# A change to a kernel

A Trainium2 kernel in raw Bass. Each change is traced through the code before it is run; then its result is given, and at the end why.

## The kernel

This version passes the check below. Parts that the changes do not touch are left out, as marked.

~~~python
import struct
from contextlib import ExitStack
import concourse.bass as bass
from concourse import mybir
def gnn_program(nc, x, src, dst, src_real, etype, attr, wf, wr, wft, wrt, attnt, w_self, w_neigh, rel_f, rel_b, loop_w,
                bias_f, bias_b, bias_self, wp, wp_b, w_pos, q1, k1, v1, ln1_s, ln1_b, q2, k2, v2, ln2_s, ln2_b,
                inv_w, inv_b, out, layers=4):
    f32, i32 = mybir.dt.float32, mybir.dt.int32
    ALU, ACT, AX = mybir.AluOpType, mybir.ActivationFunctionType, mybir.AxisListType
    P = 128
    N, C = 3125, 256
    NP = x.shape[0]
# ... lines 13 to 16 left out
    G = 4
    R = 4
    T = -(-(EC + NB) // (G * R)) * G * R
    NG = T // G
# ... lines 21 to 38 left out
    KD, KS = 5, 3
# ... lines 40 to 43 left out
    with ctx:
# ... lines 45 to 49 left out
        def sem(name):
            if name not in sems:
                sems[name] = ctx.enter_context(nc.semaphore(name))
            return sems[name]
# ... lines 54 to 56 left out
        def groups(eng, body):
            for n in range(NG):
                body(n, n % R)
        PAIRS = RELS // 2
        def groups_beside(eng, body, unit):
            assert NG == PAIRS * (NB + 1)
# ... lines 63 to 69 left out
        slots_s = sb("slots_s", [P, TP * KS])
        block_d = sb("block_d", [1, T], i32)
        block_s = sb("block_s", [1, T], i32)
        rows = sb("rows", [P, R * G, 264])
# ... lines 74 to 76 left out
        big1 = sb("big1", [P, NB * C])
# ... lines 78 to 116 left out
        table3 = [dram("table3a", [NP, 2 * D]), dram("table3b", [NP, 2 * D])]
# ... lines 118 to 122 left out
        sd_i, ss_i = slots_d[:, :].bitcast(i32), slots_s[:, :].bitcast(i32)
        sd3_i = sd_i.rearrange("p (t w) -> p t w", w=KD)
        ss3_i = ss_i.rearrange("p (t w) -> p t w", w=KS)
        ss3 = slots_s[:, :].rearrange("p (t w) -> p t w", w=KS)
# ... lines 127 to 135 left out
        attr_sb = rows[:, :, :].rearrange("p a b -> p (a b)")[:, 0:2 * EC]
        rec_d = big2[:, 0:EC * KD]
        row_d = big2[:, EC * KD:EC * (KD + 1)].bitcast(i32)
        OWN = EC * (KS + 1)
        tile_block = big1[:, OWN:OWN + T]
        tile_first = big1[0:1, OWN + T:OWN + 2 * T].bitcast(i32)
        iota_t_i = big1[0:32, OWN + 2 * T:OWN + 3 * T].bitcast(i32)
        tile_ge = big1[0:32, OWN + 2 * T:OWN + 3 * T]
        node_sc = big1[:, OWN + 3 * T:OWN + 3 * T + NB * 2 * HEADS].rearrange("p (b w a) -> p b w a", w=2, a=HEADS)
        iota_t = slots_s[0:32, 0:T]
        sc0 = att[:, :, :].rearrange("p a b -> p (a b)")[:, 0:R * G * HEADS].rearrange("p (r w) -> p r w", r=R)
        low = small[:, 236:240]
        ranges = small[:, 240:244]
        shift = small[:, 244:248]
        under = small[:, 248:252]
        eps0 = small[:, 252:256]
        raw0 = small[:, 272:272 + G * HEADS]
        first_src = small[:, 296:297].bitcast(i32)
        first_attr = small[:, 297:299]
        next_i = small[0:P - 1, 300:301].bitcast(i32)
        next_f = small[0:P - 1, 301:302]
        falls = small[:, 302:304]
        msgA = msg[:, :].rearrange("p (r g w) -> p r g w", r=R, g=G)
        res3 = msg[:, 0:R * G * W3].rearrange("p (r g w) -> p r g w", r=R, g=G)
        oneT = msg[:, R * G * W3:R * G * (W3 + P)].rearrange("p (r g w) -> p r g w", r=R, g=G)
        qk3 = big1[:, 0:R * G * D].rearrange("p (r g w) -> p r g w", r=R, g=G)
        rows4 = rows[:, :, :].rearrange("p (r g) w -> p r g w", g=G)
        emb = big2[:, 0:NB * D]
        q_sb = big2[:, NB * D:2 * NB * D]
        tab1 = acc[:, 0:5 * 512]
        tab = big2[:, NB * D:NB * D + 5 * 512]
        tab0 = msg[:, 0:NB * 2 * ROW0]
        xt_all = big1[:, :].rearrange("p (k n) -> p k n", k=2)
        rel_res = [big2[:, i * 512:(i + 1) * 512] for i in range(12)] + [msg[:, i * 512:(i + 1) * 512] for i in range(4)]
        pb_ring = msg[:, 4 * 512:8 * 512].rearrange("p (s w) -> p s w", s=4)
        src_i, dst_i, et_i, part_i = [big2[:, i * EC:(i + 1) * EC].bitcast(i32) for i in range(4)]
        left = big2[:, 4 * EC:4 * EC + SW]
        sort_end = 4 * EC + SW
        def chunk_column(i):
            return big2[:, i * NCH:(i + 1) * NCH]
        head_i, last_i = chunk_column(0).bitcast(i32), chunk_column(1).bitcast(i32)
        pure, mixed, bin_c, upto, look_c, pos_c, junk_c = [chunk_column(i) for i in range(2, 9)]
        single_i = big2[:, 9 * NCH:9 * NCH + NSG].bitcast(i32)
        bin_s, look_s, pos_s, junk_s = [big2[:, 9 * NCH + i * NSG:9 * NCH + (i + 1) * NSG] for i in range(1, 5)]
        eq_c = big1[:, 0:NB * NCH].rearrange("p (s c) -> p s c", s=NB)
        eq_s = big2[:, 9 * NCH + 5 * NSG:9 * NCH + (5 + NB) * NSG].rearrange("p (s c) -> p s c", s=NB)
        ge_s = big2[0:32, 9 * NCH + (5 + NB) * NSG:9 * NCH + (5 + NB) * NSG + T]
        KEPT = 5 * 512
        kept = msg[:, KEPT:KEPT + SORTED]
        singles = msg[:, KEPT + SORTED:KEPT + SORTED + NSG]
        to_c = msg[:, KEPT + SORTED + NSG:KEPT + SORTED + NSG + NCH].bitcast(i32)
        to_s = msg[:, KEPT + SORTED + NSG + NCH:KEPT + SORTED + 2 * NSG + NCH].bitcast(i32)
        codes_t = xs[:, :, :].rearrange("p a b -> p (a b)")[:, 0:-(-T // P) * P].rearrange("p (k n) -> p k n", n=P)
        decoded = [onehot[:, :, :, :].rearrange("p r g n -> p (r g n)")[:, i * T:(i + 1) * T].bitcast(i32) for i in range(2)]
        decoded.append(xts[:, 1:5, :].rearrange("p a b -> p (a b)")[:, 0:T].bitcast(i32))
        WP, WP_POS, LN1_S, LN1_B, LN2_S, LN2_B, EPS5, EPS6 = [cols[:, i:i + 1] for i in range(8)]
        w_loop, loop_bias = xs[:, 0:2, :], xs[0:1, 2, :]
        w_p = wring[:, 0, :, 0:D]
        w_qkv = {"e3a": wring[:, 1, 0, 0:3 * D], "e3b": wring[:, 1, 1, 0:3 * D]}
        w_inv = wring[:, 0, 0, D:D + C]
        inv_bias = wring[:, 0, 1, D:D + C]
        ln1_scale, ln1_bias = bias[:, 0, 0:D], bias[:, 0, D:2 * D]
        ln_cols = {"e3a": (LN1_S, LN1_B), "e3b": (LN2_S, LN2_B)}
        projtab = big2[:, 0:2 * 5 * 512].rearrange("p (s j w) -> p s j w", s=2, j=5)
        def bc(ap, shape):
            return ap.to_broadcast(shape)
        STAGES, AGAIN = ["e0", "e1", "e2f", "e2b", "e3a", "e3b"], "e0x"
        turn = {s: n for n, s in enumerate(STAGES)} | {AGAIN: 0}
        groups0 = {s: NG * n for s, n in turn.items()}
        by_tile = dict.fromkeys(["e3a", "e3b"], G)
        SUMS = ADDS = dict.fromkeys(turn, 1) | {"e2b": 2} | by_tile
        sums0 = {s: sum(NG * SUMS[x] for x in STAGES[:n]) for s, n in turn.items()}
        adds0 = {s: sum(NG * ADDS[x] for x in STAGES[:n]) for s, n in turn.items()}
        onehots0 = {s: NG * (n - 1) for s, n in turn.items() if n > 0}
        def of(s, name):
            return name + "_again" if s == AGAIN else name
        def gathered(s, n, h):
            return 16 * G * (NG // R) * turn[s] + (16 * G // R) * (n - h) + 16 * G
        def gather_loop(pool, s, table, width, slots, words, word, free):
            for n in range(NG):
                h = n % R
                free(n, h)
                pool.nop(nofuse=True)
                for k in range(G):
                    j = h * G + k
                    at = (n * G + k) * words + word
                    nc.gpsimd.indirect_dma_start(
# ... lines 223 to 228 stand in the diff
            def free(n, h):
                if s == "e0":
                    after(pool, f"records_loaded{h}", (16 * G // R) * (n - h) + 16 * G)
                after(pool, of(s, "e0_ms"), n - R + 1)
            return free
        def rows_weighted(pool, s):
            return lambda n, h: after(pool, "att_res", NG * ATTENTIONS.index(s) + n - R + 1 if n >= R else 0)
        def one_hot(dve, s, slots, words, n, h):
            loc = slots[:, bass.ds(n * (G * words), G * words)].rearrange("p (t w) -> p t w", w=words)[:, :, 2:3]
            nc.vector.tensor_tensor(onehot[:, h, :, :], bc(here[s].unsqueeze(1), [P, G, P]),
                                    bc(loc, [P, G, P]), ALU.is_equal).then_inc(sem(of(s, "tile_onehot")), 1)
        def tile_blocks(block, n, engine):
            _, numbers = nc.values_load_multi_w_load_instructions(
                block[0:1, bass.ds(n * G, G)], engines=(engine,), min_val=0, max_val=NB - 1,
                skip_runtime_bounds_check_because="a count of blocks, cut off at NB - 1 when it was made")
            return numbers
        def summed(s, n):
            return sums0[s] + SUMS[s] * (n + 1)
        def sum_of(s, n, k, width):
            if s in ("e0", AGAIN):
                return ps[:, G * (n % 2) + k, 0:width]
            if s == "e2b":
                return ps[:, (2 * n + k // 2) % 3 * 2 + k % 2, 0:width]
            if s in ATTENTIONS:
                return ps[:, 4 + k, 0:width]
            at = k % 2 * 256
            return ps[:, n % 2 * 2 + k // 2, at:at + width]
        def adder(dve, s, block, n, width, before=None):
            of_tile = tile_blocks(block, n, mybir.EngineType.DVE)
            sums, adds = G // SUMS[s], G // ADDS[s]
            def add(k):
                b = of_tile[k]
                if k % sums == 0:
                    after(dve, of(s, "group_sum"), sums0[s] + SUMS[s] * n + k // sums + 1)
                if before is None:
                    dve.drain()
                else:
                    before(k)
                added = nc.vector.tensor_tensor(acc[:, bass.ds(b * width, width)], acc[:, bass.ds(b * width, width)],
                                                sum_of(s, n, k, width), ALU.add)
                if k % adds == adds - 1:
                    added.then_inc(sem(of(s, "group_added")), 1)
                return added
            return add
        def add_group(dve, s, block, n, width):
            add = adder(dve, s, block, n, width)
            for k in range(G):
                add(k)
        def sum_group(pe, s, n, h, width, rhs):
            sums, adds = G // SUMS[s], G // ADDS[s]
            for k in range(G):
                if k % adds == 0:
                    if s == "e2b":
                        after(pe, "group_added", adds0[s] + max(2 * n + k // 2 - 2, 0))
                    elif s in ATTENTIONS:
                        after(pe, "group_added", adds0[s] + max(n * G + k - G + 1, 0))
                    else:
                        after(pe, of(s, "group_added"), adds0[s] + max(n - 1, 0))
                last = nc.tensor.matmul(sum_of(s, n, k, width), onehot[:, h, k, :], rhs(k), start=True, stop=True)
                if k % sums == sums - 1:
                    last.then_inc(sem(of(s, "group_sum")), 1)
        def sum_pe(pe, s, width, loop=groups):
            def body(n, h):
                after(pe, "tile_onehot", onehots0[s] + n + 1)
                after(pe, f"rows_ready{h}", gathered(s, n, h))
                sum_group(pe, s, n, h, width, lambda k: rows[:, h * G + k, 0:width])
            loop(pe, body)
        AHEAD = 2
        def next_one_hot(dve, s, slots, words, n):
            if n < NG:
                after(dve, "group_sum", summed(s, n - R) if n >= R else 0)
                one_hot(dve, s, slots, words, n, n % R)
        def sum_dve(dve, s, slots, words, block, width, loop=groups):
            for n in range(AHEAD):
                next_one_hot(dve, s, slots, words, n)
            def body(n, h):
                next_one_hot(dve, s, slots, words, n + AHEAD)
                add_group(dve, s, block, n, width)
            loop(dve, body)
        DENSE = {"d0": (x_sb, 256, 2 * ROW0), "d1": (x_sb, 256, 512)}
        first = {s: NB * n for n, s in enumerate(DENSE)}
# ... lines 310 to 313 left out
        def dense_act(act, s):
            src_sb, width, _ = DENSE[s]
            def stage_block(it, j):
                nc.scalar.activation(xs[:, j, 0:width], src_sb[:, bass.ds((5 * it + j) * width, width)],
                                     ACT.Copy).then_inc(sem("block_xs"), 1)
            def body(it, more=True):
                for j in range(5):
                    after(act, "block_out", first[s] + 5 * it + j - 4)
                    after(act, "block_tr", first[s] + 5 * it + j + 1)
                    nc.scalar.activation(xts[:, j, 0:width], ps[:, j % 2, 0:width], ACT.Copy)\
# ... lines 324 to 326 left out
                if s == "d0":
                    for j in range(5):
                        after(act, "block_out", first[s] + 5 * it + j + 1)
                        nc.scalar.activation(
                            node_sc[:, bass.ds(5 * it + j, 1), :, :].rearrange("p b w a -> p (b w) a"),
                            ps[:, 2 + j, 0:2 * ROW0].rearrange("p (w c) -> p w c", w=2)[:, :, F0:ROW0], ACT.Copy)\
                            .then_inc(sem("d0_sc"), 1)
                        nc.scalar.activation(tab0[:, bass.ds((5 * it + j) * (2 * ROW0), 2 * ROW0)], ps[:, 2 + j, 0:2 * ROW0],
# ... lines 335 to 342 left out
        def dense_pe(pe, s, weights):
            _, width, wide = DENSE[s]
            kin = width // P
# ... lines 346 to 364 left out
        def table_store(sp, s, table, width, tab, whole):
            def body(it):
                after(sp, "block_ev", first[s] + 5 * it + 5)
                rows_of = tab[:, bass.ds(it * (5 * width), 5 * width)] if whole else tab[:, 0:5 * width]
                sp.dma_start(table[bass.ds(it * (5 * P), 5 * P), :].rearrange("(j p) w -> p j w", p=P),
                             rows_of.rearrange("p (j w) -> p j w", w=width)).then_inc(sem("table_stored"), 16)
            blocks(sp, body)
        TABLE_STORED = {s: 16 * (NB // 5) * (n + 1) for n, s in enumerate(["d0", "t2", "t3"])}
# ... lines 373 to 387 left out
        def count_bin(dve, b):
            kbf, *_ = scratch_gd
# ... lines 390 to 393 left out
        def rank_bin(dve, b, steps):
            kbf, mask, scan, rank = scratch_gd
            nc.vector.tensor_scalar(mask, kbf, iota[:, bass.ds(b, 1)], 0.0, ALU.is_equal, ALU.add,
                                    accum_out=cnt[:, bass.ds(b, 1)]).then_inc(steps, 1)
# ... lines 398 to 400 left out
            nc.vector.scalar_tensor_tensor(scan, scan, base[:, bass.ds(b, 1)], mask, ALU.add, ALU.mult).then_inc(steps, 1)
# ... lines 402 to 405 left out
        def whole_tiles(dve, tot, width, ti, tf, link):
            p = tot.shape[0]
            link(nc.vector.tensor_scalar(tf[0:p, 0:width], tot, float(P - 1), None, ALU.add))
            link(nc.vector.tensor_copy(ti[0:p, 0:width], tf[0:p, 0:width]))
            link(nc.vector.tensor_scalar(ti[0:p, 0:width], ti[0:p, 0:width], 7, None, ALU.logical_shift_right))
            link(nc.vector.tensor_copy(tf[0:p, 0:width], ti[0:p, 0:width]))
# ... lines 412 to 491 left out
        def count_codes(dve, bins, eq, counts, width, link):
            link(nc.vector.tensor_tensor(eq, bc(iota[:, 0:NB].unsqueeze(2), [P, NB, width]),
                                         bc(bins.unsqueeze(1), [P, NB, width]), ALU.is_equal))
# ... lines 495 to 513 left out
        def code_rows(dve, bins, eq, table, before, look, pos, junk, to, width, link):
            link(nc.vector.tensor_tensor(eq, eq, bc(table[:, 0:NB].unsqueeze(2), [P, NB, width]), ALU.mult))
# ... lines 516 to 538 left out
        def scatter(pool):
            for c in range(EC):
# ... lines 541 to 543 left out
                nc.gpsimd.indirect_dma_start(
                    out=recs_d[:, :], out_offset=bass.IndirectOffsetOnAxis(ap=row_d[:, c:c + 1], axis=0),
                    in_=rec_d[:, c * KD:(c + 1) * KD], in_offset=None,
# ... lines 547 to 549 left out
        def place_codes(pool):
            single_rows = codes.rearrange("r (w a) -> (r w) a", a=1)
            for i in range(NCH + NSG):
# ... lines 553 to 560 left out
                nc.gpsimd.indirect_dma_start(
                    out=rows_out[:, :], out_offset=bass.IndirectOffsetOnAxis(ap=at, axis=0), in_=what, in_offset=None,
# ... lines 563 to 584 left out
        def e0_act(act, s):
            def reverse(n, h):
                after(act, of(s, "e0_ms"), n - R + 1)
                after(act, of(s, f"rows_ready{h}"), gathered(s, n, h))
                for k in range(G):
                    last = nc.scalar.activation(lin0[:, h, k, :], rows4[:, h, k, ROW0:2 * ROW0], ACT.Copy,
                                                scale=slots_d[:, bass.ds(n * (G * KD) + (k * KD + 4), 1)])
# ... lines 592 to 615 left out
        def e0_dve(dve, s):
# ... lines 617 to 623 left out
            def step(n, h):
# ... lines 625 to 630 left out
                rec = slots_d[:, bass.ds(n * (G * KD), G * KD)].rearrange("p (t w) -> p t w", w=KD)
# ... lines 632 to 637 left out
                if s == "e0":
                    nc.vector.tensor_tensor(rec[:, :, 2], rec[:, :, 2], tile_block[:, bass.ds(n * G, G)], ALU.subtract)
# ... lines 640 to 657 left out
            def finish():
                weighted(NG - 1, (NG - 1) % R)
                add_group(dve, s, block_d, NG - 2, W0D)
                add_group(dve, s, block_d, NG - 1, W0D)
                dve.wait_ge(sem(of(s, "group_added")), NG)
            return step, finish
        CHUNKS = [(0, 2), (2, 5), (5, 10), (10, 15), (15, 20), (20, 25)]
        CHUNK_OF = [c for c, (a, b) in enumerate(CHUNKS) for _ in range(a, b)]
        STARTS = {a: c for c, (a, b) in enumerate(CHUNKS)}
        LASTS = {b - 1: c for c, (a, b) in enumerate(CHUNKS)}
# ... lines 668 to 677 left out
        def slots_after(lag):
# ... lines 679 to 681 left out
            return {step: m for m, step in enumerate(steps)}
# ... lines 683 to 692 left out
        def first_norm_dve(dve, o0, den, link):
            for c, (a, b) in enumerate(CHUNKS):
# ... lines 695 to 734 left out
        def top_rows_act(act):
# ... lines 736 to 740 left out
            for c, (a, b) in enumerate(CHUNKS):
# ... lines 742 to 773 left out
        MOMENTS = {"t0": moments_in(moments), "t1": moments_in(moments), "t2": moments_in(moments), "t3": moments_in(moments), "t4": moments_in(moments), "t5": moments_in(big1)}
        def stats_block(s, m, src):
            stat6, _, _, _, _ = MOMENTS[s]
            return done(nc.vector.bn_stats(stat6[:, m, :], src))
        def mean_block(dve, s, m, stats):
            stat6, mean_var, _, _, _ = MOMENTS[s]
            after(dve, "vector", stats)
            nc.vector.bn_aggr(mean_var[:, m, :], stat6[:, m, :]).then_inc(sem(tr(s, "mean")), 1)
        def root_chunk(act, s, c, eps):
            a, b = CHUNKS[c]
            _, mean_var, std, _, _ = MOMENTS[s]
            after(act, tr(s, "mean"), per_norm(s, b))
            nc.scalar.activation(std[:, a:b], mean_var[:, a:b, 1], ACT.Sqrt, bias=eps).then_inc(sem(tr(s, "root")), 1)
        def scale_chunk(dve, s, c):
            a, b = CHUNKS[c]
            _, mean_var, std, rstd, shifted = MOMENTS[s]
# ... lines 790 to 793 left out
        def norm_block(act, s, m, dst, src):
            _, _, _, rstd, shifted = MOMENTS[s]
# ... lines 796 to 802 left out
        def kv_of(m):
            return big1[:, m * 2 * D:(m + 1) * 2 * D]
# ... lines 805 to 906 left out
        def groups_then(eng, body, unit):
# ... lines 908 to 912 left out
            for n0 in range(ahead, NG - R, R):
                for h in range(R):
                    body(n0 + h, h)
            for n in range(NG - R, NG):
# ... lines 917 to 1097 left out
                nc.scalar.activation(x_of(m), ps[:, Y_BANK[m % 4], 0:C], ACT.Copy).then_inc(sem("t5_x"), 1)
# ... lines 1099 to 1129 left out
        def att_groups(eng, step):
            for n in range(R):
                step(n, n, NG - n)
            for n0 in range(R, NG - R, R):
                for h in range(R):
                    step(n0 + h, h, NG)
            for n in range(NG - R, NG):
                step(n, n % R, NG - n)
        def att_act(act, s):
            start = NG * ATTENTIONS.index(s)
# ... lines 1140 to 1155 left out
        def att_pe(pe, s):
            start = NG * ATTENTIONS.index(s)
# ... lines 1158 to 1163 left out
            def queries(n, h):
# ... lines 1165 to 1167 left out
                for k in range(G):
                    b = of_tile[k]
                    last = nc.tensor.matmul(ps[:, 2 + h % 2, k * D:(k + 1) * D], oneT[:, h, k, :],
                                            q_sb[:, bass.ds(b * D, D)], start=True, stop=True)
                last.then_inc(sem("att_q"), 1)
            def sums(n, h):
                after(pe, "att_res", start + n + 1)
# ... lines 1175 to 1186 left out
            sums(NG - 2, (NG - 2) % R)
            sums(NG - 1, (NG - 1) % R)
        def att_dve(dve, s):
            start = NG * ATTENTIONS.index(s)
            def one_before(n, k):
                after(dve, "group_added", adds0[s] + n * G + k)
            def step(n, h, left):
# ... lines 1194 to 1208 left out
                if left > 2:
                    after(dve, "group_sum", summed(s, n + 2 - R) if n + 2 >= R else 0)
                    one_hot(dve, s, slots_s, KS, n + 2, (h + 2) % R)
# ... lines 1212 to 1215 left out
            def weighted(n, h):
                after(dve, "att_p", start + n + 1)
                nc.vector.tensor_tensor(
                    res3[:, h, :, 0:D].rearrange("p g (a d) -> p g a d", d=HD),
                    rows4[:, h, :, D:2 * D].rearrange("p g (a d) -> p g a d", d=HD),
                    bc(res3[:, h, :, D:W3].unsqueeze(3), [P, G, H3, HD]), ALU.mult).then_inc(sem("att_res"), 1)
            one_hot(dve, s, slots_s, KS, 0, 0)
            one_hot(dve, s, slots_s, KS, 1, 1)
            att_groups(dve, step)
            weighted(NG - 1, (NG - 1) % R)
            add_group(dve, s, block_s, NG - 2, W3)
            add_group(dve, s, block_s, NG - 1, W3)
        block_ = ctx.enter_context(nc.Block())
        @block_.sync
        def _(sp):
# ... lines 1231 to 1263 left out
            def records_load(n, h):
                after(sp, f"records_loaded{h}", (16 * G // R) * (n - h))
                _, starts = nc.values_load_multi_w_load_instructions(
                    tile_first[0:1, bass.ds(n * G, G)], engines=(mybir.EngineType.SP,), min_val=0, max_val=OFF + (T - 1) * P,
                    skip_runtime_bounds_check_because="128 * tile, less what blocks before fell short, or OFF more")
                for k in range(G):
                    sp.dma_start(slots_d[:, bass.ds((n * G + k) * KD, KD)], recs_d[bass.ds(starts[k], P), :])\
# ... lines 1271 to 1282 left out
            if layers > 2:
                weight(bias[:, 1, :], bias_f.rearrange("(a n) -> a n", a=1).partition_broadcast(P), "pf_bias")
                rk = rel_f.rearrange("r (k p) c -> r k p c", p=P)
                def w_load(q, s):
                    for k in range(2):
                        for r in range(2):
                            sp.dma_start(wring[:, s, k, r * C:(r + 1) * C],
                                         rk[bass.ds(q * 2 + r, 1), k, :, :].rearrange("a p c -> p (a c)"))\
# ... lines 1291 to 1293 left out
                def pairs(q, s, more):
                    for g in range(NB // 5):
                        after(sp, "pf_ev", NB * q + 5 * g + 5)
                        for r in range(2):
                            sp.dma_start(table2f[bass.ds((q * 2 + r) * NP + g * 5 * P, 5 * P), :]
# ... lines 1299 to 1324 left out
                def pb_store(m, q):
                    after(sp, "pb_ev", m * PAIRS + q + 1)
                    sp.dma_start(table2b.rearrange("(r n) c -> n r c", n=NP)[bass.ds(m * P, P), 2 * q:2 * q + 2, :],
# ... lines 1328 to 1333 left out
            if layers > 3:
# ... lines 1335 to 1340 left out
                    weight(w_p[:, k, :], wp[k * P:(k + 1) * P, :], "w_loaded")
                for s, qkv in (("e3a", (q1, k1, v1)), ("e3b", (q2, k2, v2))):
                    for i, w in enumerate(qkv):
                        weight(w_qkv[s][:, i * D:(i + 1) * D], w, "w_loaded")
                weight(w_inv, inv_w, "w_loaded")
                row("w_loaded", inv_bias, inv_b)
                row("w_loaded", ln1_scale, ln1_s)
                row("w_loaded", ln1_bias, ln1_b)
                for dst_ap, src_ap in ((WP, wp_b), (WP_POS, w_pos), (LN1_S, ln1_s), (LN1_B, ln1_b), (LN2_S, ln2_s), (LN2_B, ln2_b)):
                    column("w_loaded", dst_ap, src_ap)
                def table_rows(s, table):
                    for c in range(NB // 5):
                        after(sp, tr(s, "tabled"), per_block(s, 5 * c + 5))
                        sp.dma_start(table[5 * c * P:(5 * c + 5) * P, :].rearrange("(j p) w -> p j w", p=P),
                                     big1[:, 5 * c * 2 * D:(5 * c + 5) * 2 * D].rearrange("p (j w) -> p j w", w=2 * D))\
                            .then_inc(sem("table_stored"), 16)
                table_rows("t2", table3[0])
                table_rows("t3", table3[1])
                full = N // P
                for c in range(NB // 5):
                    after(sp, tr("t5", "normed"), per_norm("t5", 5 * c + 5))
                    last = min(5 * c + 5, full)
                    sp.dma_start(out[5 * c * P:last * P, :].rearrange("(b p) c -> p b c", p=P), x3[:, 5 * c:last, :])\
                        .then_inc(sem("out_stored"), 16)
                sp.dma_start(out[full * P:N, :], x_sb[0:N - full * P, full * C:(full + 1) * C]).then_inc(sem("out_stored"), 16)
                sp.wait_ge(sem("out_stored"), 16 * (NB // 5 + 1))
        @block_.gpsimd
        def _(pool):
            pool.iota(iota_i[:, :], [[1, P]], base=0, channel_multiplier=0).then_inc(sem("iota"), 1)
            pool.iota(iota_t_i, [[1, T]], base=0, channel_multiplier=0).then_inc(sem("iota"), 1)
            pool.memset(ident[:, :], 0.0).then_inc(sem("consts"), 1)
            pool.memset(tri[:, :], 1.0).then_inc(sem("consts"), 1)
            pool.memset(ones[:, :], 1.0).then_inc(sem("consts"), 1)
            pool.memset(slots_d[:, :], 0.0).then_inc(sem("consts"), 1)
            pool.wait_ge(sem("consts"), 4)
            pool.affine_select(out=ident[:, :], in_=ident[:, :], compare_op=ALU.not_equal, fill=1.0, base=0,
                               pattern=[[-1, P]], channel_multiplier=1).then_inc(sem("consts"), 1)
            pool.affine_select(out=tri[:, :], in_=tri[:, :], compare_op=ALU.is_gt, fill=0.0, base=0,
                               pattern=[[1, P]], channel_multiplier=-1).then_inc(sem("consts"), 1)
            pool.memset(sd3[:, :, 2:3], -1.0).then_inc(sem("fill"), 1)
            pool.memset(slots_s[:, 0:T], NO_EDGE).then_inc(sem("fill"), 1)
            pool.wait_ge(sem("gd_known"), 1)
            scattering = nc.gpsimd.value_load(unsorted[0:1, 0:1])
            with pool.If(scattering != 0):
                pool.wait_ge(sem("gd_rows"), 1)
                pool.wait_ge(sem("gd_filled"), 32)
                scatter(pool)
                for h in range(2):
                    pool.wait_ge(sem(f"gd_placed{h}"), 16 * SC_EDGES * (EC // SC_EDGES // 2))
            pool.sem_inc(sem("gd_scattered"), 1)
            pool.wait_ge(sem("attr_ranged"), 1)
            pool.wait_ge(sem("table_stored"), TABLE_STORED["d0"])
            gather_loop(pool, "e0", table0, 2 * ROW0, sd_i, KD, 0, rows_scored(pool, "e0"))
            pool.wait_ge(sem("e0_known"), 1)
            once_more = nc.gpsimd.value_load(again[0:1, 0:1])
            with pool.If(once_more != 0):
                gather_loop(pool, AGAIN, table0, 2 * ROW0, sd_i, KD, 0, rows_scored(pool, AGAIN))
            if layers > 1:
                pool.wait_ge(sem("e0_done"), 1)
                pool.iota(to_c, [[P, NCH]], base=TRASH_C // CHUNK, channel_multiplier=1).then_inc(sem("gs_trash"), 1)
                pool.iota(to_s, [[P, NSG]], base=TRASH_S, channel_multiplier=1).then_inc(sem("gs_trash"), 1)
                for h in range(2):
                    pool.wait_ge(sem(f"top_stored{h}"), TOP_STORED[h])
                gather_loop(pool, "e1", table1, C, sd_i, KD, 0, rows_summed(pool, "e1"))
                pool.wait_ge(sem("gs_filled"), 16)
                pool.wait_ge(sem("gs_rows"), 2)
                pool.nop(nofuse=True)
                place_codes(pool)
            if layers > 2:
                for s in range(2):
                    pool.wait_ge(sem(f"pf_stored{s}"), 32 * PAIRS * (NB // 5) // 2)
                gather_loop(pool, "e2f", table2f, C, sd_i, KD, 1, rows_summed(pool, "e2f"))
                for s in range(4):
                    pool.wait_ge(sem(f"pb_stored{s}"), 16 * PAIRS * NB // 4)
                pool.wait_ge(sem("gs_decoded"), 3)
                gather_loop(pool, "e2b", table2b, C, ss_i, KS, 1, rows_summed(pool, "e2b"))
            if layers > 3:
                clear_sums(pool, "t2_x")
                pool.wait_ge(sem("table_stored"), TABLE_STORED["t2"])
                gather_loop(pool, "e3a", table3[0], 2 * D, ss_i, KS, 0, rows_weighted(pool, "e3a"))
# ... lines 1421 to 1426 stand in the diff
            for k in range(2):
                nc.scalar.activation(wring[:, 0, k, F0:ROW0], ps[:, 2, k * HEADS:(k + 1) * HEADS], ACT.Copy)
                last = nc.scalar.activation(wring[:, 0, k, ROW0 + F0:2 * ROW0], ps[:, 2, (2 + k) * HEADS:(3 + k) * HEADS], ACT.Copy)
            last.then_inc(sem("w0_done"), 1)
            act.wait_ge(sem("x_loaded"), 16)
            dense_act(act, "d0")
            e0_act(act, "e0")
            act.wait_ge(sem("e0_known"), 1)
            once_more = nc.scalar.value_load(again[0:1, 0:1])
            with act.If(once_more != 0):
                e0_act(act, AGAIN)
            act.wait_ge(sem("e0_under"), 1)
            nc.scalar.activation(eps0, under, ACT.Exp).then_inc(sem("e0_eps"), 1)
            if layers > 1:
                top_rows_act(act)
            if layers > 2:
                relate_act(act)
                def pb_xt(m, q):
                    if q == PAIRS // 2:
                        after(act, "pb_mm", m * PAIRS)
                        nc.scalar.activation(xts[:, 0, :].rearrange("p (k n) -> p k n", k=2), xt_all[:, :, bass.ds(m * P, P)],
                                             ACT.Copy).then_inc(sem("pb_xt"), 1)
                groups_beside(act, lambda n, h: None, pb_xt)
                act.wait_ge(sem("loop_loaded"), 16 * 3)
                nc.scalar.activation(w_loop, w_loop, ACT.Copy, scale=2.0).then_inc(sem("loop_twice"), 1)
                for m in range(NB):
                    self_act(act, m)
            if layers > 3:
                act.wait_ge(sem("w_loaded"), W_LOADED["t2"])
                act.wait_ge(sem("cols_ready"), 1)
                enter_act(act)
                att_act(act, "e3a")
                between_act(act)
                att_act(act, "e3b")
                leave_act(act)
        @block_.vector
        def _(dve):
            dve.wait_ge(sem("iota"), 2)
            link(nc.vector.tensor_copy(iota[:, :], iota_i[:, :]))
            dve.wait_ge(sem("consts"), 6)
            nc.vector.memset(EPS5, 1e-5)
            nc.vector.memset(EPS6, 1e-6)
            sort_keys(dve, link)
            dve.wait_ge(sem("fill"), 2)
            dve.wait_ge(sem("first_edge"), 32)
            link(nc.vector.tensor_copy(sd3_i[:, :, 0:1], bc(first_src.unsqueeze(1), [P, TP, 1])))
            link(nc.vector.tensor_copy(sd3[:, :, 3:5], bc(first_attr.unsqueeze(1), [P, TP, 2])))
            dve.sem_inc(sem("fill_edge"), 1)
            kbf = scratch_gd[0]
            link(nc.vector.memset(falls[:, :], 0.0))
            link(nc.vector.tensor_scalar(next_i, next_i, 7, None, ALU.logical_shift_right))
            link(nc.vector.tensor_copy(next_f, next_i))
            link(nc.vector.tensor_tensor(falls[0:P - 1, 1:2], kbf[0:P - 1, EC - 1:EC], next_f, ALU.is_gt))
            link(nc.vector.tensor_tensor(prod[:, 0:EC - 1], kbf[:, 0:EC - 1], kbf[:, 1:EC], ALU.is_gt))
            link(nc.vector.tensor_reduce(falls[:, 0:1], prod[:, 0:EC - 1], AX.X, ALU.max))
            link(nc.vector.tensor_tensor(falls[:, 0:1], falls[:, 0:1], falls[:, 1:2], ALU.add))
            for b in range(BINS):
                count_bin(dve, b)
            dve.wait_ge(sem("gd_count"), BINS)
            dve.wait_ge(sem("gs_filled"), 16)
            link(nc.vector.tensor_copy(iota_t, iota_t_i))
            sort_tiles(dve, link)
            both = attr_sb.rearrange("p (f w) -> p w f", w=2)
            link(nc.vector.tensor_reduce(small[:, 0:2], both, AX.X, ALU.max))
            link(nc.vector.tensor_reduce(small[:, 2:4], both, AX.X, ALU.min))
            dve.sem_inc(sem("attr_ranged"), 1)
            dve.wait_ge(sem("sort_blocks"), 1)
            link(nc.vector.tensor_copy(unsorted[:, 0:1], ps[0:1, 0, FALLS:FALLS + 1]))
            link(nc.vector.tensor_scalar(in_order[:, 0:1], ps[0:1, 0, FALLS:FALLS + 1], 0.0, None, ALU.is_equal))
            first_f = rows[0:1, :, :].rearrange("p a b -> p (a b)")[:, 2 * EC:2 * EC + T]
            for half in range(2):
                link(nc.vector.tensor_scalar(first_f[:, half * (T // 2):(half + 1) * (T // 2)], ps[0:1, 6 + half, 0:T // 2],
                                             float(-OFF), in_order[:, 0:1], ALU.add, ALU.mult))
            link(nc.vector.scalar_tensor_tensor(first_f, iota_t[0:1, :], float(P), first_f, ALU.mult, ALU.add))
            link(nc.vector.tensor_scalar(tile_first, first_f, float(OFF), None, ALU.add))
            dve.sem_inc(sem("gd_known"), 1)
            blocks_of_tiles(dve, link)
            ranking = nc.vector.value_load(unsorted[0:1, 0:1])
            with dve.If(ranking != 0):
                with dve.Fori(0, BINS) as b:
# ... lines 1507 to 1558 left out
            if layers > 1:
                top_rows_dve(dve)
                dve.wait_ge(sem("block_ev"), first["d1"] + NB)
                nc.vector.memset(rows[:, :, C:C + 1], 1.0).then_inc(sem("ones_col"), 1)
# ... lines 1563 to 1581 left out
                for i in range(SORT_IT):
                    for h in range(R):
                        if h < 3:
                            group(i * R + (R + h), h, lambda n: top_of(dve, h), lambda n: less_top(dve, h))
                        else:
                            group(i * R + (R + h), h)
                            dve.drain()
                            nc.vector.tensor_copy(kept[:, bass.ds(i * 24, 24)].rearrange("p (r w) -> p r w", r=3), top8[:, 0:3, :])
# ... lines 1590 to 1636 left out
                for i in range(rest, NG // R):
                    for h in range(R):
                        group(i * R + h, h)
                dve.wait_ge(sem("group_added"), adds0["e1"] + NG)
# ... lines 1641 to 1645 left out
            if layers > 2:
# ... lines 1647 to 1685 left out
                dve.wait_ge(sem("group_added"), adds0["e2f"] + ADDS["e2f"] * NG)
# ... lines 1687 to 1690 left out
                sum_dve(dve, "e2b", slots_s, KS, block_s, C + 1)
# ... lines 1692 to 1694 left out
                dve.wait_ge(sem("group_added"), adds0["e2b"] + ADDS["e2b"] * NG)
            if layers > 3:
# ... lines 1697 to 1700 left out
                dve.wait_ge(sem("group_added"), adds0["e3a"] + ADDS["e3a"] * NG)
# ... lines 1702 to 1704 left out
                dve.wait_ge(sem("group_added"), adds0["e3b"] + ADDS["e3b"] * NG)
                leave_dve(dve)
        @block_.tensor
        def _(pe):
# ... lines 1709 to 1728 left out
            if layers > 1:
# ... lines 1730 to 1732 left out
                def e1_groups(eng, body):
# ... lines 1734 to 1750 left out
                    for i in range(COUNTED // R + 2, NG // R):
# ... lines 1752 to 1838 left out
~~~

## The check

Each version is built for the chip and then run in the instruction-level simulator with its race detector on. The run must end, and the outputs must be finite and agree with the reference within bounds. A version can fail by a data race, a semaphore race, a deadlock, NaN or inf, wrong values, a read of memory that it has not written, or a refusal by the build. The simulator fills memory that was never written with NaN and refuses most reads of bytes that still belong to an earlier tile.

## Change 1, to the kernel above

~~~diff
--- before.py
+++ after.py
@@ -223,6 +223,8 @@
                         out=rows[:, j, 0:width], out_offset=None, in_=table[:, :],
                         in_offset=bass.IndirectOffsetOnAxis(ap=slots[:, at:at + 1], axis=0),
                     ).then_inc(sem(of(s, f"rows_ready{h}")), 16)
+        def narrow(width):
+            return table3[1].rearrange("n (a w) -> (n a) w", w=width)
         def rows_summed(pool, s):
             return lambda n, h: after(pool, "group_sum", summed(s, n - R) if n >= R else 0)
         def rows_scored(pool, s):
@@ -1421,6 +1423,18 @@
                 clear_sums(pool, "att_emb")
                 pool.wait_ge(sem("table_stored"), TABLE_STORED["t3"])
                 gather_loop(pool, "e3b", table3[1], 2 * D, ss_i, KS, 0, rows_weighted(pool, "e3b"))
+                pool.wait_ge(sem("att_res"), 2 * NG)
+                copy_rows = big1[:, 0:16 * C].rearrange("p (a w) -> p a w", w=C)
+                FORMS = [(lanes, C) for lanes in (128, 127, 126, 125, 124, 122, 120, 119, 112, 104, 96, 80, 64, 32)] + [(128, 64), (128, 16)]
+                for i, (lanes, width) in enumerate(FORMS):
+                    for again_i in range(2):
+                        nc.gpsimd.indirect_dma_start(
+                            out=(rows if again_i == 0 else copy_rows)[0:lanes, i, 0:width], out_offset=None, in_=table3[1][:, 0:width] if width == C else narrow(width),
+                            in_offset=bass.IndirectOffsetOnAxis(ap=ss_i[0:lanes, (2 * i + again_i) * KS:(2 * i + again_i) * KS + 1], axis=0),
+                        ).then_inc(sem(f"more_rows{again_i}_{i % 2}"), 16)
+                for again_i in range(2):
+                    for h in range(2):
+                        pool.wait_ge(sem(f"more_rows{again_i}_{h}"), 16 * len(FORMS) // 2)
         @block_.scalar
         def _(act):
             act.wait_ge(sem("w0_scores"), 1)
~~~

### Trace

1. The hunks in order.
 - Hunk 1 adds `narrow(width)`, a view of `table3[1]` as `(n a) w`. It allocates nothing.
 - Hunk 2 adds to the Pool stream, after the `e3b` gather loop: a wait on `att_res` for `2 * NG`; `copy_rows`, a view of `big1[:, 0:16 * C]`; 16 forms, each gathered twice (into `rows` and into `copy_rows`); four new semaphores `more_rows{0,1}_{0,1}`; and four closing waits.

2. Shapes. `FORMS` has 14 lane counts plus `(128, 64)` and `(128, 16)`, so 16 entries with i = 0..15.
 - `rows` is `[P, R * G, 264]` = [P, 16, 264]: i = 15 is the last slot and 256 columns fit in 264.
 - `copy_rows` needs 16 * 256 = 4096 columns. `big1` is `[P, NB * C]`. The tail store of `out` uses `full` = 3125 // 128 = 24 whole blocks plus a remainder, so NB = 25 and `big1` has 6400 columns.
 - Both destinations stay inside their tensors.

3. Sources and indices. Is each gather in bounds?
 - For i = 0 the index columns are 0 and 3, and for i = 15 they are 90 and 93, all word 0 of a slot record.
 - `gather_loop(pool, "e3b", table3[1], 2 * D, ss_i, KS, 0, ...)` already uses word 0 of the same records as row indices into the same table. Tiles 0..31 of the slots are therefore written and hold valid rows.
 - In the narrow view an index below NP addresses one of the first NP rows of a view with more rows than that, which lies inside written table rows.
 - `table3[1][:, 0:256]` must fit `2 * D` columns. The assignment of D is not printed. `kv_of` lays 2D columns per block over `big1`, whose block is 256, and `e3b` stores and reads the full table width, so 2D = 256 is consistent.
 - The table was stored before `pool.wait_ge(sem("table_stored"), TABLE_STORED["t3"])`, so nothing unwritten is read.

4. Engine legality. GpSimd issues an indirect DMA, source DRAM, destination SBUF, no PSUM. The Trainium skill's DMA page gives indirect DMA to GpSimd. Partition counts such as 127 or 119 only alter how many engines carry data; that page says SWDGE posts all 16 increments whatever the shape. Each transfer therefore adds its full 16.

5. Semaphore counts. Forms with even i number 8 and so do those with odd i. Each of the four semaphores gets 8 * 16 = 128. The wait is `16 * len(FORMS) // 2` = 16 * 16 // 2 = 128. It can be met only when all eight transfers are complete, so early partial counts from overlapping transfers cannot satisfy it. No other increments of these names are printed. Deadlock through them is closed by the equality.

6. Does `pool.wait_ge(sem("att_res"), 2 * NG)` terminate, and what does it prove?
 - `weighted` increments `att_res` once per group; `start = NG * ATTENTIONS.index(s)`, so `e3a` brings it to NG and `e3b` to 2NG.
 - The last increment is from `weighted(NG - 1, (NG - 1) % R)` of `e3b`, which needs nothing from the Pool beyond work already issued.
 - At that value DVE has finished its last read of `rows4[:, h, :, D:2 * D]`. That instruction waits on `att_p`, which follows the scores of the same group; the lines for the scores are left out, but the weights depend on them.
 - The `rows` copies are thereby ordered after the attention reads of `rows`. `qk3` in `big1[:, 0:R * G * D]` feeds the same scores and is finished by the same chain.

7. Who uses `big1` after `att_res` reaches 2NG? The store of `kv` by `table_rows("t3", table3[1])` reads `big1`, and its completion was awaited through `TABLE_STORED["t3"]` before the `e3b` gather. That use is closed.

8. One more use is printed: `MOMENTS = {... "t4": moments_in(moments), "t5": moments_in(big1)}`. Stage `t5` takes its `stat6`, `mean_var`, `std`, `rstd` and `shifted` from `big1`.
 - `stats_block` writes `stat6[:, m, :]` with `bn_stats`; `mean_block` reads that and writes `mean_var[:, m, :]`; `root_chunk` has ACT read `mean_var` and write `std`; `norm_block` has `rstd` and `shifted` among its operands.
 - `t5` belongs to the end: its `normed` semaphore drives the store of `out`, and it is reached through `leave_dve(dve)` and `leave_act(act)` after `e3b`.

9. What orders `t5` against the new copies? DVE after its last `weighted` runs `add_group` for NG - 2 and NG - 1, waits `group_added` for `adds0["e3b"] + ADDS["e3b"] * NG`, then enters `leave_dve`. No printed wait on DVE, ACT, PE or SP names `more_rows...`; they were created by this diff and are waited on only by the Pool. In the other direction, the Pool's only wait is `att_res`, which fires before those last additions and before every `t5` instruction. The two streams run unordered from that point.

10. Do the bytes meet? The copies write columns i * 256 to i * 256 + width.
 - First form: columns 0..255 on 128 partitions. Second: 256..511 on 127. Middle, i = 7: 1792..2047 on 119. i = 13: 3328..3583 on 32. i = 14 and 15: 3584..3647 and 3840..3855 on 128.
 - The body of `moments_in` is left out, so its offset is not shown. The same function takes the separate buffer `moments` for the other stages, and its contents are small: 25 * 6 for `stat6`, 25 * 2 for `mean_var`, and about 25 each for the other three, some 275 columns. A layout from the start of the passed buffer puts `stat6` about 0..149 and the remainder up to about 275, within forms 0 and 1.
 - Only an offset past the copied columns would avoid this, and a helper that also serves `moments` has little reason for one.

11. Consequence. The DMA write into `big1` and the `bn_stats` write, the `bn_aggr` read and the ACT reads of the same columns have no ordering edge. Whether the gathered floats land before the statistics (harmless values) or between `bn_stats` and its use (wrong norms) depends on timing. A race detector working from ordering flags it in either case.

12. `rows` after `e3b`: no printed reader or writer follows in `t5`; `x_of(m)`, `x3` and `x_sb` carry the output. The omitted tail could touch `rows`, which the printed text does not show. SBUF space is unchanged, since both destinations are existing tensors.

13. Weighing: counts, bounds, indices and operand rules close. The fault expected first is the unordered sharing of `big1` between the second copies and the `t5` moments. Its remaining doubt is the unseen offset in `moments_in`. The forecast is a data race.

Verdict before the run: it fails with a data race (chance of passing: 13 in 100).

### Result

The version failed with a data race.

~~~text
RaceCondition: Single-core race (core 0)
WRITE(big1) without proper synchronization with prior op WRITE(big1) that updates more_rows1_0 to 16, but this WRITE only waited on more_rows1_0 >= 0. The prior op is SDMA packets on SWDGE queue 0 (qPoolDynamic) engines 0,1,2,3,4,5,6,7,8,9,10,11,12,13,14,15 (#5307 on engine 0).
Prior Instruction I-30874 :  PL DMACopy out=[dt.float32@big1_set:[[6400, 128], [1, 256]]] in=[dt.float32@table3b_set:[[256, 3200], [1, 256]], dt.int32@slots_s_set+3:[[2499, 128], [1, 1]], R[Pool_last_index_30872]] queue=qPoolDynamic mode=Copy oob_is_err=True cce_op=AluOpType.bypass single_packet=False ant_dge_precooked=False  update:S[more_rows1_0]+=16
Current Instruction I-120665 : DVE BNStats wait:S[t5_x]>=1 out=[dt.float32@big1_set:[[6400, 128], [1, 6]]] in=[dt.float32@x_sb_set:[[6400, 128], [1, 256]]]  update:S[vector]++1
~~~

## Trying a fix

Step 9 names the missing edge: DVE's `BNStats` (I-120665) waits only on `t5_x`, while Pool's I-30874, the first copy into `big1`, raises `more_rows1_0` to 16. DVE needs the full 128 of all four `more_rows` semaphores before `leave_dve`.

~~~diff
--- before.py
+++ after.py
@@ -1718,4 +1718,7 @@
                 att_dve(dve, "e3b")
                 dve.wait_ge(sem("group_added"), adds0["e3b"] + ADDS["e3b"] * NG)
+                for again_i in range(2):
+                    for half in range(2):
+                        dve.wait_ge(sem(f"more_rows{again_i}_{half}"), 16 * 8)
                 leave_dve(dve)
         @block_.tensor
~~~

Eight gathers of 16 make each semaphore's 128, so DVE enters `leave_dve` only after all copies have landed; ACT's `t5` reads follow through `mean`. No cycle arises: Pool waits for `att_res`, which DVE has already raised by then. No space or semaphore is added. The remaining risk is a left-out ACT or PE access to `big1` or `rows` that precedes DVE's signals; none was reported before this one, so passing is likely. Chance of passing: 88 in 100.

The patched version passed the check.

The pass confirms that completion waits before `leave_dve` cure the `big1` race; the patched version was not run on a chip. "DVE needs the full 128 of all four" asks too much for the reported race: only `more_rows1_0` and `more_rows1_1` count copies into `big1`. That ACT's `t5` reads follow through `mean` is printed for `root_chunk` alone; the waits of `norm_block` are left out. The `rows` waits guard a possible use in left-out lines and were not tested alone. Given up is any overlap of these gathers with the DVE's part of `leave_dve`.

## Why change 1 failed

The rule is that a DMA write into a borrowed slice of a live buffer must be complete, here by a wait on its semaphore, before any later read or write of the same bytes; in this kernel, where the Pool itself waits for all the `more_rows` semaphores, a slice that no later access touches needs no further wait. By the Trainium skill's DMA page, only the full semaphore count shows that data has landed. Before the change the Pool stream ended with the `e3b` gathers, whose destination is `rows`, so no Pool transfer into `big1` was in flight at `t5`.

The outputs could be wrong on a chip: a late row could overwrite statistics before `bn_aggr` reads them (not run).

The trace in hindsight. The forecast was right. Steps 8 to 10 decided it, and they hold: `moments_in(big1)`, no wait on `more_rows` outside the Pool, and the first form over columns 0 to 255.

Step 10 estimated the offset, since the body of `moments_in` is left out; the message settles it, with `stat6` written at column 0. Step 12's doubt about later uses of `rows` stays open, because the patched version also waits for those copies.

To carry over. When an added DMA borrows a slice of a live buffer, list every later view of that buffer, scratch handed to helpers included, and check that each access either touches other bytes (here whole float32 columns) or is ordered after the DMA's completion, for example by a wait for its full count.
